# A change to a kernel

A Trainium2 kernel in Tile for eight cores. Each change is traced through the code before it is run; then its result is given, and at the end why.

## The inputs

From the reference program:

~~~python
kernel_name = 'mk_prb_d1_jaxref_r4_4f3c0f'
~~~

The reference program's inputs, by name, type and shape, before any split over the cores:

~~~text
L0_attn_x: bfloat16 [8, 1024, 256]
L0_attn_Wq: bfloat16 [256, 256]
L0_attn_Wk: bfloat16 [256, 256]
L0_attn_Wv: bfloat16 [256, 256]
L0_attn_Eq: bfloat16 [129, 16]
L0_attn_Ek: bfloat16 [129, 16]
L0_attn_Ev: bfloat16 [129, 16]
L0_ffn_w_router: bfloat16 [256, 8]
L0_ffn_wi: bfloat16 [8, 256, 1024]
L0_ffn_wo: bfloat16 [8, 1024, 256]
~~~

## The kernel

This version passes the check below.

~~~python
import concourse.bass as bass
from concourse import mybir
BF = mybir.dt.bfloat16
F32 = mybir.dt.float32
I32 = mybir.dt.int32
ALU = mybir.AluOpType
ACTF = mybir.ActivationFunctionType
AX = mybir.AxisListType
RW = 32 * 192 + 64
def input_shard_spec():
    return {"L0_attn_x": (("core_a", "core_b", "hbm"), None, None)}
def kernel(tc, ins, outs):
    from contextlib import ExitStack
    nc = tc.nc
    V, S, G, PE = nc.vector, nc.scalar, nc.gpsimd, nc.tensor
    x_d = ins["L0_attn_x"]
    out = outs[0]
    def mm(o, lhsT, rhs, start=True, stop=True):
        return PE.matmul(o, lhsT=lhsT, rhs=rhs, start=start, stop=stop, skip_group_check=True)
    scr0 = nc.dram_tensor("scr0", [256, 16], BF, kind="Internal")
    scr1 = nc.dram_tensor("scr1", [256, 16], BF, kind="Internal")
    skw = {(g, s): nc.dram_tensor(f"skw{g}{s}", [128, RW], BF, kind="Internal") for g in range(4) for s in "qk"}
    es = ExitStack()
    with es:
        base = es.enter_context(tc.sbuf_pool(name="base", bufs=1))
        lgp = es.enter_context(tc.psum_pool(name="lgp", bufs=2))
        pop = es.enter_context(tc.psum_pool(name="pop", bufs=1))
        msp = es.enter_context(tc.psum_pool(name="msp", bufs=3))
        def bank(name="mb"):
            return msp.tile([128, 512], F32, name=name, tag="mb")
        mo = ExitStack()
        mpool = mo.enter_context(tc.sbuf_pool(name="mpool", bufs=1, side="right"))
        eo_ = ExitStack()
        early = eo_.enter_context(tc.sbuf_pool(name="early", bufs=1, side="right"))
        xt = base.tile([128, 8, 256], BF, name="xt")
        xv = x_d[0].rearrange("(t p) d -> p t d", p=128)
        for c in range(4):
            nc.sync.dma_start(out=xt[:, 2 * c:2 * c + 2, :], in_=xv[:, 2 * c:2 * c + 2, :])
        Er, Eb = {}, {}
        for nm in ("q", "k", "v"):
            d = ins["L0_attn_E" + nm]
            Er[nm] = early.tile([128, 16], BF, name="Er" + nm)
            nc.scalar.dma_start(out=Er[nm][:], in_=d[0:128, :])
            Eb[nm] = early.tile([128, 2, 16], BF, name="Eb" + nm)
            nc.scalar.dma_start(out=Eb[nm][:, 0, :], in_=d[0:1, :].partition_broadcast(128))
            nc.scalar.dma_start(out=Eb[nm][:, 1, :], in_=d[128:129, :].partition_broadcast(128))
        Er1q = early.tile([128, 16], BF, name="Er1q")
        nc.scalar.dma_start(out=Er1q[:], in_=ins["L0_attn_Eq"][1:129, :])
        Wraw = {}
        for nm in ("q", "k", "v"):
            Wraw[nm] = early.tile([128, 2, 256], BF, name="W" + nm)
            nc.sync.dma_start(out=Wraw[nm][:], in_=ins["L0_attn_W" + nm][:, :].rearrange("(k p) e -> p k e", p=128))
        wr = early.tile([128, 2, 8], BF, name="wr")
        nc.sync.dma_start(out=wr[:], in_=ins["L0_ffn_w_router"][:, :].rearrange("(k p) e -> p k e", p=128))
        ident = base.tile([128, 128], BF, name="ident")
        identL = base.tile([128, 128], BF, name="identL")
        identR = base.tile([128, 128], BF, name="identR")
        ones = base.tile([128, 128], BF, name="ones")
        triu = base.tile([128, 128], BF, name="triu")
        anti = base.tile([128, 128], BF, name="anti")
        iota_c = base.tile([128, 128], BF, name="iota_c")
        mneg = {s: base.tile([128, 128], BF, name="mneg" + s) for s in "qk"}
        V.memset(ones[:], 1.0)
        G.affine_select(out=ident[:], in_=ones[:], pattern=[[-1, 128]], compare_op=ALU.is_equal, fill=0.0,
                        base=0, channel_multiplier=1)
        G.affine_select(out=anti[:], in_=ones[:], pattern=[[1, 128]], compare_op=ALU.is_equal, fill=0.0,
                        base=-127, channel_multiplier=1)
        G.memset(mneg["q"][:], -1.0)
        G.memset(mneg["k"][:], -1.0)
        G.affine_select(out=mneg["q"][:], in_=mneg["q"][:], pattern=[[1, 128]], compare_op=ALU.is_ge, fill=0.0,
                        base=-127, channel_multiplier=1)
        G.affine_select(out=mneg["k"][0:64], in_=mneg["k"][0:64], pattern=[[1, 128]], compare_op=ALU.is_ge, fill=0.0,
                        base=-63, channel_multiplier=1)
        G.affine_select(out=mneg["k"][64:128], in_=mneg["k"][64:128], pattern=[[1, 128]], compare_op=ALU.is_ge,
                        fill=0.0, base=-127, channel_multiplier=1)
        G.affine_select(out=triu[:], in_=ones[:], pattern=[[1, 128]], compare_op=ALU.is_ge, fill=0.0,
                        base=0, channel_multiplier=-1)
        G.iota(iota_c[:], pattern=[[1, 128]], base=0, channel_multiplier=0, allow_small_or_imprecise_dtypes=True)
        V.memset(identL[:], 0.0)
        V.memset(identR[:], 0.0)
        V.tensor_copy(identL[0:64, 0:64], ident[0:64, 0:64])
        V.tensor_copy(identR[64:128, 64:128], ident[64:128, 64:128])
        pidx = base.tile([128, 1], I32, name="pidx")
        pmod = base.tile([128, 1], I32, name="pmod")
        rowc = base.tile([128, 2], F32, name="rowc")
        G.iota(pidx[:], pattern=[[0, 1]], base=0, channel_multiplier=1)
        V.tensor_single_scalar(pmod[:], pidx[:], 31, op=ALU.bitwise_and)
        V.tensor_scalar(rowc[:, 0:1], pmod[:], 17.0, None, op0=ALU.is_equal)
        V.tensor_scalar(rowc[:, 1:2], pmod[:], 16.0, None, op0=ALU.is_equal)
        A = {nm: base.tile([128, 4, 1024], BF, name="A" + nm) for nm in ("q0", "q1", "k0", "k1")}
        Vt = [base.tile([128, 8, 288], BF, name=f"V{i}") for i in range(2)]
        EVT = base.tile([128, 256, 16], BF, name="EVT")
        EVC = base.tile([128, 64, 2, 16], BF, name="EVC")
        OT = base.tile([128, 4, 1024], BF, name="OT")
        OTp = base.tile([128, 4, 1024], BF, name="OTp")
        TK = base.tile([128, 128], BF, name="TK")
        TQ = base.tile([128, 128], BF, name="TQ")
        NB = 3
        bqs = [base.tile([128, 4, 832], BF, name=f"bq{i}") for i in range(NB)]
        bks = [base.tile([128, 4, 832], BF, name=f"bk{i}") for i in range(NB)]
        for b in bks + bqs:
            G.memset(b[:], 0.0)
        pp_ = es.enter_context(tc.sbuf_pool(name="pp_", bufs=3))
        st_ = ExitStack()
        stp = st_.enter_context(tc.sbuf_pool(name="stp", bufs=1))
        stgs = [stp.tile([128, 64 + 16 * 192], BF, name=f"stg{i}") for i in range(3)]
        for i, s_ in enumerate(stgs):
            G.memset(s_[:], 0.0)
        st = early.tile([128, 8, 6], F32, name="st")
        mv = early.tile([128, 8, 2], F32, name="mv")
        rstd = early.tile([128, 8], F32, name="rstd")
        nmr = early.tile([128, 8], F32, name="nmr")
        epst = early.tile([128, 1], F32, name="epst")
        V.memset(epst[:], 1e-5)
        for t in range(8):
            V.bn_stats(st[:, t, :], xt[:, t, :])
            V.bn_aggr(mv[:, t, :], st[:, t, :])
        S.activation(rstd[:], mv[:, :, 1], ACTF.Ln, bias=epst[:])
        S.activation(rstd[:], rstd[:], ACTF.Exp, scale=-0.5)
        V.scalar_tensor_tensor(nmr[:], mv[:, :, 0], -1.0, rstd[:], op0=ALU.mult, op1=ALU.mult)
        xh = mpool.tile([128, 8, 256], BF, name="xh")
        xhT = early.tile([128, 2, 1024], BF, name="xhT")
        xlT = early.tile([128, 2, 1024], BF, name="xlT")
        Wp = {}
        for nm in ("q", "k"):
            Wp[nm] = early.tile([128, 2, 16, 32], BF, name="Wp" + nm)
            G.memset(Wp[nm][:], 0.0)
            for k in range(2):
                G.tensor_copy(Wp[nm][:, k, :, 0:16], Wraw[nm][:, k, :].rearrange("p (h d) -> p h d", d=16))
        Dd = {}
        for nm in ("q", "k", "v"):
            Dd[nm] = early.tile([128, 2, 16], BF, name="D" + nm)
            for i in range(2):
                V.tensor_tensor(Dd[nm][:, i, :], Er[nm][:], Eb[nm][:, i, :], op=ALU.subtract)
        Dq1 = early.tile([128, 16], BF, name="Dq1")
        V.tensor_tensor(Dq1[:], Er1q[:], Eb["q"][:, 0, :], op=ALU.subtract)
        ppt = early.tile([128, 2, 16], F32, name="ppt")
        pdf = early.tile([128, 2, 16], F32, name="pdf")
        ppr = early.tile([128, 2], F32, name="ppr")
        V.tensor_tensor(ppt[:, 0, :], Dd["q"][:, 0, :], Dd["k"][:, 0, :], op=ALU.mult)
        for a, nm in enumerate("qk"):
            V.tensor_tensor(pdf[:, a, :], Eb[nm][:, 1, :], Eb[nm][:, 0, :], op=ALU.subtract)
        V.tensor_tensor(ppt[:, 1, :], pdf[:, 0, :], pdf[:, 1, :], op=ALU.mult)
        V.reduce_sum(ppr[:], ppt[:], axis=AX.X)
        V.tensor_tensor(ppr[:, 0:1], ppr[:, 0:1], ppr[:, 1:2], op=ALU.subtract)
        Ds = early.tile([128, 2, 4, 32], BF, name="Ds")
        V.memset(Ds[:], 0.0)
        V.tensor_copy(Ds[:, 0, :, 0:16], Dd["k"][:, 1:2, :].to_broadcast([128, 4, 16]))
        V.tensor_copy(Ds[:, 1, :, 0:16], Dq1[:].unsqueeze(1).to_broadcast([128, 4, 16]))
        V.tensor_copy(Ds[:, 0, :, 17:18], ppr[:, 0:1].unsqueeze(1).to_broadcast([128, 4, 1]))
        for n, (tab, mov) in enumerate(((TK, anti), (TQ, ident))):
            tp = bank("tp")
            mm(tp[:, 0:128], Ds[:, n, :, :], mov[:])
            V.tensor_copy(tab[:], tp[:, 0:128])
        bvec = base.tile([128, 4], F32, name="bvec")
        bp = bank("bp")
        for a, nm in enumerate(("q", "k")):
            ebs = early.tile([128, 2, 4, 32], BF, name="Ebs" + nm)
            V.memset(ebs[:], 0.0)
            for i in range(2):
                V.tensor_copy(ebs[:, i, :, 0:16], Eb[nm][:, i:i + 1, :].to_broadcast([128, 4, 16]))
                mm(bp[:, 2 * a + i:2 * a + i + 1], ebs[0:1, i, :, :], ones[0:1, 0:1])
        for i in range(2):
            V.tensor_tensor(bvec[:, i:i + 1], bp[:, i:i + 1], rowc[:, 0:1], op=ALU.add)
            V.tensor_tensor(bvec[:, 2 + i:3 + i], bp[:, 2 + i:3 + i], rowc[:, 1:2], op=ALU.subtract)
        for t in range(8):
            V.tensor_scalar(xh[:, t, :], xt[:, t, :], mv[:, t, 0:1], rstd[:, t:t + 1], op0=ALU.subtract, op1=ALU.mult)
        ev = 0
        for hf in range(2):
            for k in range(2):
                tp = bank("tp")
                for tt in range(4):
                    t = hf * 4 + tt
                    mm(tp[:, tt * 128:(tt + 1) * 128], xh[:, t, k * 128:(k + 1) * 128], ident[:])
                (S.copy if k else V.tensor_copy)(xhT[:, k, hf * 512:(hf + 1) * 512], tp[:])
        def proj(g):
            for a, nm in enumerate(("k", "q")):
                b0 = 2 if nm == "k" else 0
                for hf in range(2):
                    pj = bank("pj")
                    for k in range(2):
                        mm(pj[:], Wp[nm][:, k, 4 * g:4 * g + 4, :], xhT[:, k, hf * 512:(hf + 1) * 512], k == 0, k == 1)
                    for i in range(2):
                        dst = A[nm + str(i)][:, g, hf * 512:(hf + 1) * 512]
                        bv = bvec[:, b0 + i:b0 + i + 1]
                        if i == 0:
                            S.activation(dst, pj[:], ACTF.Identity, bias=bv)
                        else:
                            V.tensor_scalar(dst, pj[:], bv, None, op0=ALU.add)
        for g in range(4):
            proj(g)
        for i in range(2):
            G.memset(Vt[i][:], 1.0)
        for t in range(8):
            pj = bank("pj")
            for k in range(2):
                mm(pj[:, 0:256], xhT[:, k, t * 128:(t + 1) * 128], Wraw["v"][:, k, :], k == 0, k == 1)
            for i in range(2):
                V.tensor_tensor(Vt[i][:, t, 0:272].rearrange("p (h d) -> p h d", d=17)[:, :, 0:16],
                                pj[:, 0:256].rearrange("p (h d) -> p h d", d=16),
                                Eb["v"][:, i:i + 1, :].to_broadcast([128, 16, 16]), op=ALU.add)
        def ev_tables():
            zt = early.tile([128, 16], BF, name="zt")
            V.memset(zt[:], 0.0)
            nc.sync.dma_start(out=scr0[0:128, :], in_=zt[:])
            nc.sync.dma_start(out=scr0[128:256, :], in_=Dd["v"][:, 0, :])
            nc.sync.dma_start(out=scr1[0:128, :], in_=Dd["v"][:, 1, :])
            nc.sync.dma_start(out=scr1[128:256, :], in_=zt[:])
            G.memset(EVC[:], 0.0)
            for i, sc in enumerate((scr0[:, :], scr1[:, :])):
                er = early.tile([128, 128, 16], BF, name="er")
                nc.sync.dma_start(out=er[:], in_=bass.AP(tensor=sc.tensor, offset=sc.offset + 16,
                                                         ap=[[16, 128], [16, 128], [1, 16]]))
                for c4 in range(4):
                    tp = bank("tp")
                    mm(tp[:], anti[:], er[:, c4 * 32:c4 * 32 + 32, :])
                    S.copy(EVT[:, i * 128 + c4 * 32:i * 128 + c4 * 32 + 32, :],
                           tp[:].rearrange("p (c d) -> p c d", d=16))
            G.tensor_copy(EVC[64:128, :, 0, :], EVT[64:128, 192:256, :])
            G.tensor_copy(EVC[0:64, :, 1, :], EVT[0:64, 0:64, :])
        slot = mpool.tile([128, 8, 8], F32, name="slot")
        prb = mpool.tile([128, 8, 8], BF, name="prb")
        def router():
            for t2 in range(4):
                tp = bank("tp")
                for tt in range(2):
                    t = t2 * 2 + tt
                    xf = early.tile([128, 256], F32, name="xf", bufs=2)
                    xl = early.tile([128, 256], BF, name="xl", bufs=2)
                    G.tensor_scalar(xf[:], xt[:, t, :], mv[:, t, 0:1], rstd[:, t:t + 1],
                                    op0=ALU.subtract, op1=ALU.mult)
                    G.tensor_tensor(xl[:], xf[:], xh[:, t, :], op=ALU.subtract)
                    for k in range(2):
                        mm(tp[:, k * 256 + tt * 128:k * 256 + (tt + 1) * 128], xl[:, k * 128:(k + 1) * 128], ident[:])
                V.tensor_copy(xlT[:, :, t2 * 256:(t2 + 1) * 256], tp[:].rearrange("p (k l) -> p k l", k=2))
            lgs = early.tile([128, 8, 8], F32, name="lgs")
            m8 = early.tile([128, 8, 8], F32, name="m8")
            rp = bank("rp")
            for t in range(8):
                for n, (src, k) in enumerate(((xhT, 0), (xhT, 1), (xlT, 0), (xlT, 1))):
                    mm(rp[:, t * 8:t * 8 + 8], src[:, k, t * 128:(t + 1) * 128], wr[:, k, :], n == 0, n == 3)
            V.tensor_copy(lgs[:], rp[:, 0:64].rearrange("p (t e) -> p t e", e=8))
            for t in range(8):
                V.max(m8[:, t, :], lgs[:, t, :])
            mk = early.tile([128, 2, 8, 8], BF, name="mk")
            for kk in range(2):
                V.tensor_tensor(mk[:, kk], lgs[:], m8[:, :, kk:kk + 1].to_broadcast([128, 8, 8]), op=ALU.is_equal)
            pr = early.tile([128, 8, 8], F32, name="pr")
            ssum = early.tile([128, 8], F32, name="ssum")
            V.tensor_tensor(pr[:], lgs[:], m8[:, :, 0:1].to_broadcast([128, 8, 8]), op=ALU.subtract)
            S.activation(pr[:], pr[:], ACTF.Exp)
            V.reduce_sum(ssum[:], pr[:], axis=AX.X)
            V.reciprocal(ssum[:], ssum[:])
            V.tensor_tensor(prb[:], pr[:], ssum[:].unsqueeze(2).to_broadcast([128, 8, 8]), op=ALU.mult)
            cp = bank("cp")
            mkf = mk[:].rearrange("p k t e -> p (k t) e")
            mm(cp[:, 0:128], triu[:], mk[:].rearrange("p k t e -> p (k t e)"), True, False)
            for s in range(15):
                mm(cp[:, (s + 1) * 8:128], ones[:], mkf[:, s:s + 1, :].to_broadcast([128, 15 - s, 8]), False, s == 14)
            cm = early.tile([128, 2, 64], F32, name="cm")
            V.tensor_tensor(cm[:], cp[:, 0:128].rearrange("p (k f) -> p k f", k=2),
                            mk[:].rearrange("p k t e -> p k (t e)"), op=ALU.mult)
            V.scalar_tensor_tensor(slot[:].rearrange("p t e -> p (t e)"), cm[:, 0, :], -1.0, cm[:, 1, :],
                                   op0=ALU.add, op1=ALU.add)
        wts = {}
        def load_wi(e):
            w = wpool.tile([128, 2, 1024], BF, name="wi")
            nc.sync.dma_start(out=w[:], in_=ins["L0_ffn_wi"][e].rearrange("(k p) f -> p k f", p=128))
            wts["i", e] = w
        def load_wo(e):
            w = wpool.tile([128, 8, 256], BF, name="wo")
            nc.sync.dma_start(out=w[:], in_=ins["L0_ffn_wo"][e].rearrange("(k p) f -> p k f", p=128))
            wts["o", e] = w
        def moe():
            DT = mpool2.tile([128, 8, 1024], BF, name="DT")
            eo = mpool2.tile([128, 8, 256], BF, name="eo")
            hst = mpool2.tile([128, 4, 8, 128], BF, name="hst")
            sprs = mpool2.tile([128, 8], F32, name="sprs")
            for eb in range(2):
                for e in range(4 * eb, 4 * eb + 4):
                    load_wi(e)
                    De = wpool.tile([128, 8, 128], BF, name="De")
                    for t in range(8):
                        G.tensor_scalar(De[:, t, :], iota_c[:], slot[:, t, e:e + 1], None, op0=ALU.is_equal)
                    gp = bank("gp")
                    for k in range(2):
                        for t in range(8):
                            mm(gp[:, k * 128:(k + 1) * 128], xh[:, t, k * 128:(k + 1) * 128], De[:, t, :], t == 0, t == 7)
                    for t in range(8):
                        mm(gp[:, 256:257], De[:, t, :], prb[:, t, e:e + 1], t == 0, t == 7)
                    ein = wpool.tile([128, 2, 128], BF, name="ein")
                    V.tensor_copy(ein[:], gp[:, 0:256].rearrange("p (k c) -> p k c", k=2))
                    V.tensor_copy(sprs[:, e:e + 1], gp[:, 256:257])
                    yield
                    for hf in range(2):
                        tp = bank("tp")
                        for tt in range(4):
                            mm(tp[:, tt * 128:(tt + 1) * 128], De[:, hf * 4 + tt, :], ident[:])
                        V.tensor_copy(DT[:, e, hf * 512:(hf + 1) * 512], tp[:])
                        yield
                    wi = wts["i", e]
                    for hf in range(2):
                        hp = bank("hp")
                        for ff in range(4):
                            f = hf * 4 + ff
                            for k in range(2):
                                mm(hp[:, ff * 128:(ff + 1) * 128], wi[:, k, f * 128:(f + 1) * 128], ein[:, k, :],
                                   k == 0, k == 1)
                        V.tensor_copy(hst[:, e % 4, hf * 4:hf * 4 + 4, :], hp[:].rearrange("p (f c) -> p f c", f=4))
                        yield
                for e2 in range(4):
                    S.activation(hst[:, e2], hst[:, e2], ACTF.Gelu_apprx_tanh)
                for e in range(4 * eb, 4 * eb + 4):
                    load_wo(e)
                    ep = bank("ep")
                    for f in range(8):
                        mm(ep[:, 0:256], hst[:, e % 4, f, :], wts["o", e][:, f, :], f == 0, f == 7)
                    V.tensor_scalar(eo[:, e, :], ep[:, 0:256], sprs[:, e:e + 1], None, op0=ALU.mult)
                    yield
            for t in range(8):
                fp = bank("fp")
                for e in range(8):
                    mm(fp[:, 0:256], DT[:, e, t * 128:(t + 1) * 128], eo[:, e, :], e == 0, e == 7)
                V.tensor_tensor(xt[:, t, :], fp[:, 0:256], xt[:, t, :], op=ALU.add)
                yield
        stn = [0]
        def tables():
            for g in range(4):
                for s in "qk":
                    src = A["k0"] if s == "q" else A["q0"]
                    tab = TQ if s == "q" else TK
                    for jp in range(2):
                        stg = stgs[stn[0] % 3]
                        stn[0] += 1
                        for th in range(2):
                            kb = [bank("kb") for _ in range(2)]
                            for tt in range(4):
                                T = th * 4 + tt
                                for jj in range(2):
                                    rows = slice(32 * (2 * jp + jj), 32 * (2 * jp + jj) + 32)
                                    mm(kb[jj][:, tt * 128:(tt + 1) * 128], src[rows, g, 128 * T:128 * T + 128], tab[rows, :])
                            for jj in range(2):
                                for tt in range(4):
                                    n = 64 + (jj * 8 + th * 4 + tt) * 192
                                    c = 127
                                    V.scalar_tensor_tensor(stg[:, n:n + 128], mneg[s][:],
                                                           kb[jj][:, tt * 128 + c:tt * 128 + c + 1],
                                                           kb[jj][:, tt * 128:tt * 128 + 128], op0=ALU.mult, op1=ALU.add)
                            yield
                        d = skw[g, s]
                        if jp == 0:
                            nc.sync.dma_start(out=d[:, 0:64 + 16 * 192], in_=stg[:])
                        else:
                            nc.sync.dma_start(out=d[:, 64 + 16 * 192:RW], in_=stg[:, 64:])
                if g < NB:
                    load_b(0, g)
        def skew(d, p0, j0, nj, T0, nT, d0, n):
            a = d[:, :]
            off = a.offset + p0 * (RW - 1) + 63 + (j0 * 8 + T0) * 192 + d0
            return bass.AP(tensor=a.tensor, offset=off, ap=[[RW - 1, 64], [8 * 192, nj], [192, nT], [1, n]])
        bsel = {}
        def load_b(hf, g):
            i = (hf * 4 + g) % NB
            bsel[hf, g] = (bqs[i], bks[i])
            for s, b in (("q", bqs[i]), ("k", bks[i])):
                d = skw[g, s]
                for h in range(2):
                    ps = slice(64 * h, 64 * h + 64)
                    for j in range(4):
                        nc.sync.dma_start(out=b[ps, j, 64 * h:64 * h + 768].rearrange("p (t c) -> p t c", c=192),
                                          in_=skew(d, 64 * h, j, 1, 4 * hf, 4, 64 * h, 192)[:, 0])
                if s == "q" and hf == 0:
                    nc.sync.dma_start(out=b[0:64, :, 768:832], in_=skew(d, 0, 0, 4, 4, 1, 0, 64)[:, :, 0])
                if s == "q" and hf == 1:
                    nc.sync.dma_start(out=b[64:128, :, 0:64], in_=skew(d, 64, 0, 4, 3, 1, 192, 64)[:, :, 0])
        PW = {}
        def step(g, hf, T, po, first, last):
            lo = hf * 512
            dl = 128 * T
            Tl = T - 4 * hf
            P = pp_.tile([128, 4, 512], BF, name="P")
            bd = min(max(dl + 64, lo), lo + 512)
            pieces = [(i, a, b) for i, a, b in ((0, lo, bd), (1, bd, lo + 512)) if b > a]
            diag = 0 <= Tl < 4
            left = T > 0 and 1 <= Tl <= 4
            right = T < 7 and -1 <= Tl <= 2
            if diag or left or right:
                bq, bk = bsel[hf, g]
            for pair in range(2):
                lg = lgp.tile([128, 2, 512], F32, name="lg", tag="lg")
                js = [(jj, pair * 2 + jj) for jj in range(2)]
                for jj, j in js:
                    rows = slice(32 * j, 32 * j + 32)
                    for n, (i, a, b) in enumerate(pieces):
                        mm(lg[:, jj, a - lo:b - lo], A[f"k{i}"][rows, g, dl:dl + 128], A[f"q{i}"][rows, g, a:b], n == 0, False)
                for jj, j in js:
                    if diag:
                        o = lg[:, jj, dl - lo:dl - lo + 128]
                        mm(o, ident[:], bq[:, j, 192 * Tl + 64:192 * Tl + 192], False, False)
                        mm(o, bk[:, j, 192 * Tl + 64:192 * Tl + 192], ident[:], False, True)
                    if left:
                        mm(lg[:, jj, dl - 64 - lo:dl - lo], identL[:], bq[:, j, 192 * Tl:192 * Tl + 64], False, False)
                    if right:
                        mm(lg[:, jj, dl + 128 - lo:dl + 192 - lo], identR[:], bq[:, j, 192 * Tl + 192:192 * Tl + 256], False, False)
                for jj, j in js:
                    if left:
                        mm(lg[0:64, jj, dl - 64 - lo:dl - lo], bk[:, j, 192 * Tl:192 * Tl + 64], ident[:, 64:128], False, True)
                    if right:
                        mm(lg[64:128, jj, dl + 128 - lo:dl + 192 - lo], bk[:, j, 192 * Tl + 192:192 * Tl + 256],
                           ident[:, 0:64], False, True)
                S.activation(P[:, pair * 2:pair * 2 + 2, :], lg[:], ACTF.Exp, scale=0.25)
            if diag:
                G.tensor_copy(PW["d"][:, Tl, g, :, :], P[:, :, dl - lo:dl - lo + 128])
            if left:
                G.tensor_copy(PW["c"][0:64, Tl - 1, g, :, :], P[0:64, :, dl - 64 - lo:dl - lo])
            if right:
                G.tensor_copy(PW["c"][64:128, Tl + 1, g, :, :], P[64:128, :, dl + 128 - lo:dl + 192 - lo])
            for j in range(4):
                h = 4 * g + j
                for pi, (i, a, b) in enumerate(pieces):
                    mm(po[32 * j:32 * j + 32, a - lo:b - lo], Vt[i][:, T, h * 17:h * 17 + 32],
                       P[:, j, a - lo:b - lo], first and pi == 0, last)
        def run(hf, g, Ts, partial):
            po = pop.tile([128, 512], F32, name="po")
            for n, T in enumerate(Ts):
                step(g, hf, T, po, n == 0, n == len(Ts) - 1)
                yield
            lo = hf * 512
            if partial:
                V.tensor_copy(OTp[:, g, lo:lo + 512], po[:])
            else:
                V.tensor_tensor(OT[:, g, lo:lo + 512], po[:], OTp[:, g, lo:lo + 512], op=ALU.add)
        def rel_v(hf, rvp):
            RV = rvp.tile([64, 128, 16], BF, name="RV")
            RVT = rvp.tile([128, 64, 16], BF, name="RVT")
            pd = PW["d"][:].rearrange("p t g j l -> p (t g j) l")
            pc = PW["c"][:].rearrange("p t g j l -> p (t g j) l")
            for b in range(4):
                rb = bank("rb")
                rv4 = rb[0:64, :].rearrange("p (h i d) -> p h i d", h=2, i=16)
                for i in range(16):
                    mm(rv4[:, :, i, :], pc[:, :, b * 16 + i], EVC[:, b * 16 + i, :, :], i == 0, False)
                for h in range(2):
                    for i in range(16):
                        pl = h * 64 + b * 16 + i
                        mm(rv4[:, h, i, :], pd[:, :, pl], EVT[:, 64 + pl, :], False, h == 1 and i == 15)
                V.tensor_copy(RV[:].rearrange("p (h b i) d -> p h b i d", h=2, b=4)[:, :, b], rv4)
            for dh in range(2):
                tb = bank("tb")
                for d8 in range(8):
                    mm(tb[:, d8 * 64:(d8 + 1) * 64], RV[:, :, dh * 8 + d8], ident[0:64, 0:64])
                V.tensor_copy(RVT[:, :, dh * 8:dh * 8 + 8], tb[:].rearrange("p (d x) -> p x d", d=8))
            return RVT
        def finalize(hf, RVT, mine, fin):
            for tl in range(4):
                t = hf * 4 + tl
                tp = bank("tp")
                for g in range(4):
                    mm(tp[:, g * 128:(g + 1) * 128], OT[:, g, t * 128:(t + 1) * 128], ident[:])
                tv = tp[:].rearrange("p (h d) -> p h d", d=32)
                rc = fin.tile([128, 16, 1], F32, name="rc", bufs=2)
                nm_ = fin.tile([128, 16, 16], F32, name="nm_", bufs=2)
                V.reciprocal(rc[:], tv[:, :, 16:17])
                V.tensor_tensor(nm_[:], tv[:, :, 0:16], RVT[:, tl * 16:(tl + 1) * 16, :], op=ALU.add)
                V.tensor_tensor(nm_[:], nm_[:], rc[:].to_broadcast([128, 16, 16]), op=ALU.mult)
                V.tensor_tensor(mine[:, tl, :], nm_[:].rearrange("p h d -> p (h d)"), xt[:, t, :], op=ALU.add)
        def send(hf, mine, every):
            with tc.collective(replica_groups=[list(range(8))], shared_outs=[every[:]], sems=1) as cc:
                (recv,) = cc.sems
                cc.remote_dma_broadcast_einops(every[:].rearrange("p r t d -> p r (t d)"),
                                               mine[:].rearrange("p t d -> p (t d)"),
                                               remote_sem=recv, repeat="R p f -> S p R f")
                cc.wait_inc(recv, 16, acquire=[every[:]])
            for r in range(8):
                (nc.sync if r % 2 == 0 else nc.scalar).dma_start(
                    out=out[r, hf * 512:(hf + 1) * 512].rearrange("(t p) d -> p t d", p=128), in_=every[:, r])
        def chain(*gens):
            for gen in gens:
                yield from gen
        def advance(gen, n):
            for _ in range(n):
                if next(gen, "end") == "end":
                    return False
            return True
        tg = tables()
        advance(tg, 4)
        ev_tables()
        A_ = chain(*[run(hf, g, (5, 6, 7) if hf == 0 else (0, 1, 2), True) for g in range(4) for hf in range(2)])
        n = 0
        mg = None
        while advance(A_, 1):
            n += 1
            advance(tg, 2)
            if n == 8:
                router()
                eo_.close()
                mpool2 = mo.enter_context(tc.sbuf_pool(name="mpool2", bufs=1, side="right", reuse_waits="tile"))
                wpool = mo.enter_context(tc.sbuf_pool(name="wpool", bufs=2, side="right", reuse_waits="tile"))
                mg = moe()
            if n > 10:
                advance(mg, 1)
        while advance(tg, 1):
            pass
        st_.close()
        pw_ = es.enter_context(tc.sbuf_pool(name="pw_", bufs=1))
        PWt = {"d": pw_.tile([128, 4, 4, 4, 128], BF, name="PWd"), "c": pw_.tile([128, 4, 4, 4, 64], BF, name="PWc")}
        PW.update(PWt)
        G.memset(PW["c"][64:128, 0], 0.0)
        for g in range(4):
            for _ in run(0, g, (4, 3, 2, 1, 0), False):
                advance(mg, 4)
            if g + NB < 4:
                load_b(0, g + NB)
            elif g + NB < 8:
                load_b(1, g + NB - 4)
        while advance(mg, 1):
            pass
        mo.close()
        fin = es.enter_context(tc.sbuf_pool(name="fin", bufs=1, side="right"))
        mines = [fin.tile([128, 4, 256], BF, name=f"mine{h}") for h in range(2)]
        everys = [fin.tile([128, 8, 4, 256], BF, name=f"every{h}") for h in range(2)]
        RVT = rel_v(0, fin)
        G.memset(PW["c"][64:128, 0], 0.0)
        finalize(0, RVT, mines[0], fin)
        send(0, mines[0], everys[0])
        G.memset(PW["c"][0:64, 3], 0.0)
        for g in range(4):
            for _ in run(1, g, (3, 4, 5, 6, 7), False):
                pass
            if g + NB < 4:
                load_b(1, g + NB)
        RVT = rel_v(1, fin)
        finalize(1, RVT, mines[1], fin)
        send(1, mines[1], everys[1])
~~~

## The check

Each version is built for the chip and then run in the instruction-level simulator with its race detector on. The run must end, and the outputs must be finite and agree with the reference within bounds. A version can fail by a data race, a semaphore race, a deadlock, NaN or inf, wrong values, a read of memory that it has not written, or a refusal by the build. The simulator fills memory that was never written with NaN and refuses most reads of bytes that still belong to an earlier tile. Tile gives a tile its slot at its first write; tiles of one tag take their slots in the order in which the code first writes them, while other ready work may be reordered; a deadlock over slots is found when the kernel is built.

## Change 1, to the kernel above

~~~diff
--- before.py
+++ after.py
@@ -98,14 +98,18 @@
         NB = 3
         bqs = [base.tile([128, 4, 832], BF, name=f"bq{i}") for i in range(NB)]
         bks = [base.tile([128, 4, 832], BF, name=f"bk{i}") for i in range(NB)]
-        for b in bks + bqs:
-            G.memset(b[:], 0.0)
+        for b in bks:
+            V.memset(b[64:128, :, 0:64], 0.0)
+            V.memset(b[0:64, :, 768:832], 0.0)
         pp_ = es.enter_context(tc.sbuf_pool(name="pp_", bufs=3))
         st_ = ExitStack()
         stp = st_.enter_context(tc.sbuf_pool(name="stp", bufs=1))
         stgs = [stp.tile([128, 64 + 16 * 192], BF, name=f"stg{i}") for i in range(3)]
-        for i, s_ in enumerate(stgs):
-            G.memset(s_[:], 0.0)
+        for s_ in stgs:
+            V.memset(s_[:, 0:64], 0.0)
+            V.memset(s_[:, 64:].rearrange("p (n c) -> p n c", c=192)[:, :, 128:192], 0.0)
+        for i in range(2):
+            V.memset(Vt[i][:], 1.0)
         st = early.tile([128, 8, 6], F32, name="st")
         mv = early.tile([128, 8, 2], F32, name="mv")
         rstd = early.tile([128, 8], F32, name="rstd")
@@ -187,10 +191,7 @@
                             S.activation(dst, pj[:], ACTF.Identity, bias=bv)
                         else:
                             V.tensor_scalar(dst, pj[:], bv, None, op0=ALU.add)
-        for g in range(4):
-            proj(g)
-        for i in range(2):
-            G.memset(Vt[i][:], 1.0)
+        proj(0)
         for t in range(8):
             pj = bank("pj")
             for k in range(2):
@@ -366,9 +367,8 @@
                 d = skw[g, s]
                 for h in range(2):
                     ps = slice(64 * h, 64 * h + 64)
-                    for j in range(4):
-                        nc.sync.dma_start(out=b[ps, j, 64 * h:64 * h + 768].rearrange("p (t c) -> p t c", c=192),
-                                          in_=skew(d, 64 * h, j, 1, 4 * hf, 4, 64 * h, 192)[:, 0])
+                    nc.sync.dma_start(out=b[ps, :, 64 * h:64 * h + 768].rearrange("p j (t c) -> p j t c", c=192),
+                                      in_=skew(d, 64 * h, 0, 4, 4 * hf, 4, 64 * h, 192))
                 if s == "q" and hf == 0:
                     nc.sync.dma_start(out=b[0:64, :, 768:832], in_=skew(d, 0, 0, 4, 4, 1, 0, 64)[:, :, 0])
                 if s == "q" and hf == 1:
@@ -410,11 +410,11 @@
                            ident[:, 0:64], False, True)
                 S.activation(P[:, pair * 2:pair * 2 + 2, :], lg[:], ACTF.Exp, scale=0.25)
             if diag:
-                G.tensor_copy(PW["d"][:, Tl, g, :, :], P[:, :, dl - lo:dl - lo + 128])
+                G.tensor_copy(PW["d"][:, :, Tl, g, :].rearrange("p l j -> p j l"), P[:, :, dl - lo:dl - lo + 128])
             if left:
-                G.tensor_copy(PW["c"][0:64, Tl - 1, g, :, :], P[0:64, :, dl - 64 - lo:dl - lo])
+                G.tensor_copy(PW["c"][0:64, :, Tl - 1, g, :].rearrange("p l j -> p j l"), P[0:64, :, dl - 64 - lo:dl - lo])
             if right:
-                G.tensor_copy(PW["c"][64:128, Tl + 1, g, :, :], P[64:128, :, dl + 128 - lo:dl + 192 - lo])
+                G.tensor_copy(PW["c"][64:128, :, Tl + 1, g, :].rearrange("p l j -> p j l"), P[64:128, :, dl + 128 - lo:dl + 192 - lo])
             for j in range(4):
                 h = 4 * g + j
                 for pi, (i, a, b) in enumerate(pieces):
@@ -431,24 +431,26 @@
             else:
                 V.tensor_tensor(OT[:, g, lo:lo + 512], po[:], OTp[:, g, lo:lo + 512], op=ALU.add)
         def rel_v(hf, rvp):
-            RV = rvp.tile([64, 128, 16], BF, name="RV")
+            RV = OTp[0:64, :, hf * 512:hf * 512 + 512]
             RVT = rvp.tile([128, 64, 16], BF, name="RVT")
-            pd = PW["d"][:].rearrange("p t g j l -> p (t g j) l")
-            pc = PW["c"][:].rearrange("p t g j l -> p (t g j) l")
+            pd = PW["d"][:].rearrange("p l t g j -> p l (t g j)")
+            pc = PW["c"][:].rearrange("p l t g j -> p l (t g j)")
             for b in range(4):
                 rb = bank("rb")
                 rv4 = rb[0:64, :].rearrange("p (h i d) -> p h i d", h=2, i=16)
                 for i in range(16):
-                    mm(rv4[:, :, i, :], pc[:, :, b * 16 + i], EVC[:, b * 16 + i, :, :], i == 0, False)
+                    mm(rv4[:, :, i, :], pc[:, b * 16 + i, :], EVC[:, b * 16 + i, :, :], i == 0, False)
                 for h in range(2):
                     for i in range(16):
                         pl = h * 64 + b * 16 + i
-                        mm(rv4[:, h, i, :], pd[:, :, pl], EVT[:, 64 + pl, :], False, h == 1 and i == 15)
-                V.tensor_copy(RV[:].rearrange("p (h b i) d -> p h b i d", h=2, b=4)[:, :, b], rv4)
+                        mm(rv4[:, h, i, :], pd[:, pl, :], EVT[:, 64 + pl, :], False, h == 1 and i == 15)
+                for h in range(2):
+                    V.tensor_copy(RV.rearrange("p g (e h b i) -> p h b i g e", h=2, b=4, i=16)[:, h, b],
+                                  rv4[:, h].rearrange("p i (g e) -> p i g e", e=4))
             for dh in range(2):
                 tb = bank("tb")
                 for d8 in range(8):
-                    mm(tb[:, d8 * 64:(d8 + 1) * 64], RV[:, :, dh * 8 + d8], ident[0:64, 0:64])
+                    mm(tb[:, d8 * 64:(d8 + 1) * 64], RV[:, (dh * 8 + d8) // 4, (d8 % 4) * 128:(d8 % 4) * 128 + 128], ident[0:64, 0:64])
                 V.tensor_copy(RVT[:, :, dh * 8:dh * 8 + 8], tb[:].rearrange("p (d x) -> p x d", d=8))
             return RVT
         def finalize(hf, RVT, mine, fin):
@@ -482,53 +484,53 @@
                 if next(gen, "end") == "end":
                     return False
             return True
+        ev_tables()
+        A_ = [run(hf, g, (5, 6, 7) if hf == 0 else (0, 1, 2), True) for g in range(4) for hf in range(2)]
         tg = tables()
-        advance(tg, 4)
-        ev_tables()
-        A_ = chain(*[run(hf, g, (5, 6, 7) if hf == 0 else (0, 1, 2), True) for g in range(4) for hf in range(2)])
+        advance(tg, 8)
         n = 0
-        mg = None
-        while advance(A_, 1):
-            n += 1
-            advance(tg, 2)
-            if n == 8:
+        for g in range(4):
+            if g < 3:
+                proj(g + 1)
+            for n, _ in enumerate(chain(A_[2 * g], A_[2 * g + 1])):
+                advance(tg, 2 if n < 2 else 1)
+            if g == 2:
                 router()
-                eo_.close()
-                mpool2 = mo.enter_context(tc.sbuf_pool(name="mpool2", bufs=1, side="right", reuse_waits="tile"))
-                wpool = mo.enter_context(tc.sbuf_pool(name="wpool", bufs=2, side="right", reuse_waits="tile"))
-                mg = moe()
-            if n > 10:
-                advance(mg, 1)
         while advance(tg, 1):
             pass
         st_.close()
+        eo_.close()
+        mpool2 = mo.enter_context(tc.sbuf_pool(name="mpool2", bufs=1, side="right", reuse_waits="tile"))
+        wpool = mo.enter_context(tc.sbuf_pool(name="wpool", bufs=2, side="right", reuse_waits="tile"))
         pw_ = es.enter_context(tc.sbuf_pool(name="pw_", bufs=1))
-        PWt = {"d": pw_.tile([128, 4, 4, 4, 128], BF, name="PWd"), "c": pw_.tile([128, 4, 4, 4, 64], BF, name="PWc")}
-        PW.update(PWt)
-        G.memset(PW["c"][64:128, 0], 0.0)
+        PW.update({"d": pw_.tile([128, 128, 4, 4, 4], BF, name="PWd"), "c": pw_.tile([128, 64, 4, 4, 4], BF, name="PWc")})
+        G.memset(PW["c"][64:128, :, 0], 0.0)
+        mg = moe()
+        fin = es.enter_context(tc.sbuf_pool(name="fin", bufs=1, side="left"))
         for g in range(4):
             for _ in run(0, g, (4, 3, 2, 1, 0), False):
-                advance(mg, 4)
+                advance(mg, 2)
             if g + NB < 4:
                 load_b(0, g + NB)
             elif g + NB < 8:
                 load_b(1, g + NB - 4)
-        while advance(mg, 1):
-            pass
-        mo.close()
-        fin = es.enter_context(tc.sbuf_pool(name="fin", bufs=1, side="right"))
-        mines = [fin.tile([128, 4, 256], BF, name=f"mine{h}") for h in range(2)]
-        everys = [fin.tile([128, 8, 4, 256], BF, name=f"every{h}") for h in range(2)]
         RVT = rel_v(0, fin)
-        G.memset(PW["c"][64:128, 0], 0.0)
-        finalize(0, RVT, mines[0], fin)
-        send(0, mines[0], everys[0])
-        G.memset(PW["c"][0:64, 3], 0.0)
+        G.memset(PW["c"][64:128, :, 0], 0.0)
+        G.memset(PW["c"][0:64, :, 3], 0.0)
         for g in range(4):
-            for _ in run(1, g, (3, 4, 5, 6, 7), False):
-                pass
+            for n, _ in enumerate(run(1, g, (3, 4, 5, 6, 7), False)):
+                advance(mg, 2)
+                if g == 2 and n == 0:
+                    while advance(mg, 1):
+                        pass
+                    mo.close()
+                    fin2 = es.enter_context(tc.sbuf_pool(name="fin2", bufs=1, side="right"))
+                    mines = [fin2.tile([128, 4, 256], BF, name=f"mine{h}") for h in range(2)]
+                    everys = [fin2.tile([128, 8, 4, 256], BF, name=f"every{h}") for h in range(2)]
+                    finalize(0, RVT, mines[0], fin2)
+                    send(0, mines[0], everys[0])
             if g + NB < 4:
                 load_b(1, g + NB)
         RVT = rel_v(1, fin)
-        finalize(1, RVT, mines[1], fin)
+        finalize(1, RVT, mines[1], fin2)
         send(1, mines[1], everys[1])
~~~

### Trace

**Step 1. The diff in order.**
- Memsets: `bqs` lose theirs. `bks` keep only `[64:128, :, 0:64]` and `[0:64, :, 768:832]`. `stgs` keep columns 0:64 and the 64-column gaps. The `Vt` memset moves earlier and to Vector.
- `proj(0)` only; projections 1 to 3 move into the main loop.
- `load_b`: four DMAs per half become one with an extra j dimension.
- `PW` layout becomes [p, l, t, g, j]; the Pool copies write it strided.
- `rel_v`: `RV` becomes a slice of `OTp`; lhsT slices and copies are re-indexed.
- Main schedule: `tables()` pacing, `router()` at g == 2, pools `mpool2`, `wpool`, `pw_`, `fin` (left), and `moe()` spread over both halves.
- `finalize(0)` and `send(0)` sit inside run(1, 2); `fin2` is opened on the right.

**Step 2. Is any `bq` byte read unwritten?** The loads write [0:64, 0:768] and [64:128, 64:832]. For hf=0, [0:64, 768:832] is added; for hf=1, [64:128, 0:64].
- Diagonal reads run from 64 (Tl=0) to 768 (Tl=3): covered on all partitions.
- Left reads start at 192·Tl. Tl=4 (hf=0, T=4) reads 768:832, which has both halves. For hf=1, Tl=4 would be T=8, which does not exist.
- Right reads with Tl=-1 occur only at hf=1, T=3, columns 0:64: rows 0:64 from the main load, rows 64:128 from the hf=1 extra.

The hole left at hf=0, [64:128, 0:64], has no reader, since `left` needs Tl>=1. So even the zero rows of `identL` meet finite data.

**Step 3. And `bk`?** Tl=4 reads 768:832: rows 64:128 are loaded, rows 0:64 memset. Tl=-1 reads 0:64: rows 0:64 are loaded, rows 64:128 memset. No load touches the two memset corners, so they stay zero through every slot reuse.

**Step 4. `stgs`.** `s_[:, 64:]` has 3072 = 16·192 columns. Data lands at n:n+128 with n = 64 + 192m, and the memset covers c 128:192. Each buffer gets all 16 blocks (jj 0..1 by T 0..7) before its DMA. The last column, 64+15·192+191 = 3135, is the end. Every byte is defined.

**Step 5. The merged skew DMA.** The source is [[6207,64],[1536,4],[192,4],[1,192]]; the destination is [64, 4, 4, 192] with j stride 832. Old j0=j gave an offset of j·8·192 = 1536j, which is the same. The largest in-row column at p=0, j=3, T=7 is 63+31·192+191 = 6206, below 6208. The t and c dims are contiguous on both sides and can fold to 768, leaving three dims. The partition is dim 0, as the Trainium skill's DMA page demands. Each destination element is named once.

**Step 6. Table pacing against `proj`.** `tables()` yields 8 times per g. `advance(tg, 8)` ends at the eighth yield of g=0, which needs only `proj(0)`.
- Loop g=0: `proj(1)`, then six trips advancing 2+2+1+1+1+1 = 8. The first resume issues the last g=0 DMA and `load_b(0,0)`, then g=1 tables, whose A slices exist.
- g=1 does tables 2 after `proj(2)`; g=2 does tables 3 after `proj(3)`.
- g=3: the first advance finishes the generator with no projection needed.

Every A slice is written before its read, and partial run g uses projection g.

**Step 7. Does the partial phase touch `bsel` or `PW`, which come later?** hf=0 with T 5..7 gives Tl 5..7; hf=1 with T 0..2 gives Tl -4..-2. `diag`, `left` and `right` are all false.

**Step 8. `b` slot reuse.** load_b(0,3) takes slot 0 after run(0,0). Slots 1 and 2 go to (1,0) and (1,1) after runs g=1 and g=2. Slot 0 goes to (1,2) after run(0,3), and slot 1 to (1,3) after run(1,0). These are fixed tiles, so the later write is ordered behind the reads.

**Step 9. `PW`.** The write view [p, l, j] is turned to [p, j, l], matching P's [p, j, 128]. The read `pd[:, pl, :]` is 64 contiguous values in (t g j), the same row order as before. For hf=0, right writes slots 0..3 less slot 0, which is memset; left writes all four. For hf=1, right's Tl=-1 fills slot 0, and left leaves slot 3, which is memset after `rel_v(0)`. Covered.

**Step 10. `RV` inside `OTp`.** `OTp[0:64, :, 0:512]` was last read by run(0,3), before `rel_v(0)`. The upper half is still needed by run(1, g), but hf=0 writes only 0:512; hf=1 writes 512:1024 after all four runs. Column e·128+h·64+b·16+i holds d = 4g+e. The read for d takes g = d//4 and columns (d%4)·128 onward: consistent. The copy has three free dims (i, g, e) in 2-byte SBUF from fp32 PSUM, which is legal.

**Step 11. Pools and space.** Left is LIFO: stp closed, then pw_, fin. Right: early closed after `router()` and `ev_tables()`, then mpool2, wpool.

The peak is with moe, in bytes. Base: xt 4096, nine 128-wide constants 2304, small 128 with padding, A 32768, Vt 9216, EVT 8192, EVC 4096, OT and OTp 16384, TK/TQ 512, b buffers 39936, giving 117632. pp_ 12288, pw_ 24576, fin (RVT) 2048: left 156544. Right: mpool 4480, mpool2 28704, wpool 21504, giving 54688. The sum is 211232 against about 208 KiB (about 212,800), so about 1,600 bytes remain. Later, fin2 is 4096+32768+128+2048 = 39040 with the moe pools gone, which is lower.

**Step 12. Is moe complete before `mo.close()`?** It yields 2·(20+4)+8 = 56 times. hf=0 consumes 40, run(1,0) 10, and run(1,1) the rest; a drain loop stands before the close. `xt` therefore has the MoE sum before `finalize(0)`, and `router()` read it earlier.

**Step 13. Slots and PSUM.** lgp 4 + pop 1 + msp 3 = 8 banks. No generator yields with an "mb" bank unread. `finalize(0)` runs while run(1,2) holds `po`, but it uses "mb" and `OT` columns 0:512, already final. The second `RVT` waits for the reads in `finalize(0)`, which come earlier in code, so there is no cycle. `send(0)` precedes `send(1)` on every core, each with its own `every` tile.

**Step 14. Weighing.** No fault was found. The riskiest new access is the unzeroed `bq`, closed by the two `s == "q"` edge loads. Next comes the space peak with about 1,600 bytes to spare. A small doubt remains over the four-dim DMA pattern and the exact limit. The forecast is a pass.

Verdict before the run: it passes the check (chance of passing: 85 in 100).

### Result

The version passed the check.

## Why change 1 passed

A near version read memory that it had not written, or went out of bounds:

~~~text
concourse.bass_interp.WorkerFailure: Worker process crashed during simulation: 1 (exit code 1), 2 (exit code 1), 3 (exit code 1), 4 (exit code 1), 5 (exit code 1), 6 (exit code 1), 7 (exit code 1), 8 (exit code 1)
Worker 1 raised RuntimeError: Attempt to read data for sbuf tensor Ak0_174 (id: 32) accessed memory that's uninitialized
(The other workers' errors are in this exception's `raised`, and on stderr.)
~~~

From that version to this one:

~~~diff
--- before.py
+++ after.py
@@ -493,8 +493,6 @@
             if g < 3:
                 proj(g + 1)
-            for _ in chain(A_[2 * g], A_[2 * g + 1]):
-                n += 1
-                if n > 2:
-                    advance(tg, 2 if n > 6 or n < 4 else 1)
+            for n, _ in enumerate(chain(A_[2 * g], A_[2 * g + 1])):
+                advance(tg, 2 if n < 2 else 1)
             if g == 2:
                 router()
~~~

The easiest place to break was the pacing of `tables()` once `proj` was spread over the loop. Each group g of `tables()` has 2·2·2 = 8 yields and reads `A["k0"]` or `A["q0"]` at index g. Those bytes are written only by `proj(g)`.

Here `advance(tg, 8)` stops at yield 8. Each loop trip then adds 2+2+1+1+1+1 = 8 through `advance(tg, 2 if n < 2 else 1)`, where `enumerate` restarts n. The totals are 16, 24 and 32 after g = 0, 1 and 2. Group g+1 is therefore traced only after `proj(g + 1)`, at the head of trip g.

The near version let n run across trips. Trip 0 gave 2+1+1+1 = 5, total 13. Trip 1 (n from 7 to 12) gave 12, total 25. Yield 25 is the first of group 3, with s = "q", so `src = A["k0"]`, while `proj(3)` comes only in trip 2.

The message names `Ak0` as uninitialized, which fits that `mm(kb[jj]...` read. It does not name the instruction, so the exact reader is likely. The deciding rule is the simulator's refusal of memory never written, together with the program order in the code.

On a chip. No chip run of this version is shown, and a pass in the simulator leaves that open.

The trace in hindsight. The forecast was right. Step 6 decided it: its counts recount exactly (8 yields per group, 8 advances per trip) and it names the projection each group needs. Step 14 ranks the unzeroed `bq` as riskiest and leaves out the pacing, though step 6 had closed it. Step 2 names the hf=0 hole but not the hf=1 hole at `[0:64, 768:832]`; that one also has no reader, since hf=1 never reaches Tl=4. The pass settles step 14's two doubts for the build and simulator: the four-dim DMA was accepted, and the 211232-byte peak fitted. Step 11's sum recounts, about 1,600 bytes below the limit of about 212,800.

To carry over. When producers are moved into a loop beside a generator that is advanced by a counter, add up the yields at the end of each trip and compare them with the last group produced. Check whether the counter restarts on each trip.
